# A change to a kernel

A Trainium2 kernel in raw Bass. Each change is traced through the code before it is run; then its result is given, and at the end why.

## The inputs

From the reference program:

~~~python
kernel_name = 'mk_perceiver_d2_seqx_r2_dd84e4'
~~~

The reference program's inputs, by name, type and shape:

~~~text
x: float32 [1, 512, 512]
ctx_1024: float32 [1, 8192, 512]
pos_BxS2: int32 [1, 8192]
mask_Bx1xSxS2_ik1: int32 [1, 1, 512, 8192]
L0_xattn_Wv: float32 [32, 32]
L0_xattn_Wk: float32 [32, 32]
L0_xattn_Wq: float32 [32, 32]
L0_xattn_Wo: float32 [512, 512]
L0_xattn_bo: float32 [512]
L0_attn_in_proj_w: float32 [512, 2048]
L0_attn_conv_w: float32 [1024, 4]
L0_attn_conv_b: float32 [1024]
L0_attn_x_proj_w: float32 [1024, 64]
L0_attn_dt_proj_w: float32 [32, 1024]
L0_attn_dt_proj_b: float32 [1024]
L0_attn_A_log: float32 [1024, 16]
L0_attn_D: float32 [1024]
L0_attn_out_proj_w: float32 [1024, 512]
L0_attn_ln_g: float32 [512]
L0_attn_ln_b: float32 [512]
L0_ffn_gate_w: float32 [8, 512]
L0_ffn_gate_bias: float32 [8]
L0_ffn_Wu: float32 [8, 2048, 512]
L0_ffn_bu: float32 [8, 2048]
L0_ffn_Wd: float32 [8, 512, 2048]
L0_ffn_bd: float32 [8, 512]
L0_ffn_sWu: float32 [2048, 512]
L0_ffn_sbu: float32 [2048]
L0_ffn_sWd: float32 [512, 2048]
L0_ffn_sbd: float32 [512]
L1_xattn_Wq: float32 [512, 512]
L1_xattn_Wk: float32 [512, 512]
L1_xattn_Wv: float32 [512, 512]
L1_xattn_Wo: float32 [512, 512]
L1_xattn_bo: float32 [512]
L1_attn_slope_rate: float32 [8, 1, 1]
L1_attn_qkvu_w: float32 [2048, 512]
L1_attn_qkvu_b: float32 [2048]
L1_attn_out_w: float32 [512, 512]
L1_attn_out_b: float32 [512]
L1_attn_theta: float32 [8, 1, 64]
L1_ffn_w_qkv: float32 [512, 1536]
L1_ffn_w_o: float32 [512, 512]
L1_ffn_g1: float32 [512]
L1_ffn_b1: float32 [512]
L1_ffn_wg: float32 [512, 8]
L1_ffn_w1: float32 [8, 512, 2048]
L1_ffn_bb1: float32 [8, 2048]
L1_ffn_w2: float32 [8, 2048, 512]
L1_ffn_bb2: float32 [8, 512]
L1_ffn_g2: float32 [512]
L1_ffn_b2: float32 [512]
~~~

## The kernel

This version passes the check below. Parts that the changes do not touch are left out, as marked.

~~~python
from contextlib import ExitStack
import concourse.bass as bass
from concourse import mybir
F32 = mybir.dt.float32
F32R = mybir.dt.float32r
BF16 = mybir.dt.bfloat16
F8 = mybir.dt.float8e4
I32 = mybir.dt.int32
ALU = mybir.AluOpType
ACT = mybir.ActivationFunctionType
AXIS_X = mybir.AxisListType.X
P = 128
T = 512
D = 512
S2 = 8192
TT = T // P
DT = D // P
H = 16
DH = D // H
E = 8
FF = 2048
BIG = 2.0 ** 67
NEG_BIG = -BIG
# ... lines 24 to 28 left out
QROWS = 3 * DH
NCH = H * NKC
DIN = 1024
NST = 16
DTR = 32
GT = DIN // P
NH = 4
# ... lines 36 to 38 left out
NU = FF // (FU * P)
# ... lines 40 to 44 left out
        self.ctx = ctx
# ... lines 46 to 51 left out
        self.xnT = self.sbuf(ctx, "xnT", [P, DT, T], F32)
        self.psum = ctx.enter_context(nc.psum_tensor("psum", [P, 8, 512], F32))
    def bank(self, n):
        return self.psum[:, n, :]
    def sbuf(self, ctx, name, shape, dt):
        self.ntmp += 1
        return ctx.enter_context(self.nc.sbuf_tensor(f"{name}_{self.ntmp}", shape, dt))
    def sem(self, name, keep=False):
        self.ntmp += 1
        s = self.nc.alloc_semaphore(name=f"{name}_{self.ntmp}")
        if not keep:
            self.live.append(s)
        return s
    def clear_old(self, e):
        for s in self.old:
            e.sem_clear(s)
        self.cleared, self.old = self.old, []
    def block_over(self):
        for s in self.cleared:
            self.nc.release_semaphore(s)
        self.cleared, self.old, self.live = [], self.live, []
    def dram(self, name, shape):
        return self.nc.dram_tensor(name, shape, F32, kind="Internal").ap()
def matmuls(e, out, terms, start=True, stop=True):
    ins = None
    for n, (lhsT, rhs) in enumerate(terms):
        ins = e.matmul(out, lhsT, rhs, start=start and n == 0, stop=stop and n == len(terms) - 1)
    return ins
# ... lines 80 to 85 left out
        def _(e):
            e.dma_start(k.x[:], k.i["x"].rearrange("o (i p) d -> p (o i) d", p=P)).then_inc(s_x, 16)
            e.wait_ge(s_x, 16)
            k.clear_old(e)
        @block.gpsimd
        def _(e):
            e.memset(k.ident[:], 0.0).then_inc(s_zero, 1)
            e.memset(k.ident_big[:], 0.0).then_inc(s_zero, 1)
            e.memset(k.ones[:], 1.0)
            e.wait_ge(s_zero, 2)
            e.affine_select(out=k.ident[:], in_=k.ident[:], compare_op=ALU.not_equal, fill=1.0, base=0,
                            pattern=[[-1, P]], channel_multiplier=1)
            e.affine_select(out=k.ident_big[:], in_=k.ident_big[:], compare_op=ALU.not_equal, fill=BIG, base=0,
                            pattern=[[-1, P]], channel_multiplier=1)
# ... lines 100 to 113 left out
        self.s_xT = k.sem("s_ln_xT")
    def dve_variance(self, v, src):
        for i in range(TT):
            v.bn_stats(self.stats[:, i, :], src[:, i, :]).then_inc(self.s_stats, 1)
        for i in range(TT):
            v.wait_ge(self.s_stats, i + 1)
            v.bn_aggr(self.mv[:, i, :], self.stats[:, i, :]).then_inc(self.s_stats, 1)
        v.wait_ge(self.s_stats, 2 * TT)
        v.tensor_scalar(self.rstd[:], self.mv[:, :, 1], 1e-5, None, ALU.add).then_inc(self.s_var, 1)
    def act_root(self, a):
        a.wait_ge(self.s_var, 1)
        a.activation(self.rstd[:], self.rstd[:], ACT.Sqrt).then_inc(self.s_root, 1)
    def dve_rows(self, v, dst, src):
        v.wait_ge(self.s_root, 1)
        v.reciprocal(self.rstd[:], self.rstd[:]).then_inc(self.s_rec, 1)
        v.wait_ge(self.s_rec, 1)
        for i in range(TT):
            v.tensor_scalar(dst[:, i, :], src[:, i, :], self.mv[:, i, 0:1], self.rstd[:, i:i + 1], ALU.subtract,
                            ALU.mult).then_inc(self.s_rows, 1)
# ... lines 133 to 143 left out
    def pe_turn(self, p, src):
        p.wait_ge(self.s_rows, TT)
        for c in range(DT):
            if c >= 2:
                p.wait_ge(self.s_xT, c - 1)
            for i in range(TT):
                ins = p.transpose(self.k.bank(c % 2)[:, i * P:(i + 1) * P], src[:, i, c * P:(c + 1) * P],
                                  self.k.ident[:])
            ins.then_inc(self.s_turned, 1)
    def dve_turned(self, v, dst, gain=None):
        for c in range(DT):
            v.wait_ge(self.s_turned, c + 1)
            if gain is None:
                v.tensor_copy(dst[:, c, :], self.k.bank(c % 2)).then_inc(self.s_xT, 1)
            else:
                v.tensor_scalar(dst[:, c, :], self.k.bank(c % 2), gain[:, 0, c:c + 1], gain[:, 1, c:c + 1],
                                ALU.mult, ALU.add).then_inc(self.s_xT, 1)
# ... lines 161 to 165 left out
    k.k0 = [k.dram(f"k0_{n}", [D, S2]) for n in ("hi", "lo")]
    k.k1 = [k.dram(f"k1_{n}", [D, S2]) for n in ("hi", "lo")]
    k.v1 = k.dram("v1_heads", [H, P, KT * DH])
# ... lines 169 to 176 left out
        norm = Norm(k, ctx)
# ... lines 178 to 187 left out
        s_vmm, s_vcp = k.sem("s_v_mm"), k.sem("s_v_copied")
# ... lines 189 to 192 left out
        k0 = [t.rearrange("(k p) n -> p k n", p=P) for t in k.k0]
        k1 = [t.rearrange("(k p) n -> p k n", p=P) for t in k.k1]
        v1 = k.v1.rearrange("h p n -> p h n")
# ... lines 196 to 277 left out
            def _(e):
                e.memset(m4, 0.0).then_inc(s_clear, 1)
                kept.pool(e, norm)
# ... lines 281 to 302 left out
                def split(s):
                    b = s % 2
                    e.wait_ge(s_raw[b], 16 * (s // 2 + 1))
                    if s >= 2:
                        e.wait_ge(s_vmm, VT * (s - 1))
                        e.wait_ge(s_k0[b], 32 * (s // 2))
                    e.tensor_copy(cx[b][0][:], raw[b][:]).then_inc(s_cxhi, 1)
                    e.wait_ge(s_cxhi, s + 1)
                    e.tensor_tensor(cx[b][1][:], raw[b][:], cx[b][0][:].bitcast(F32), ALU.subtract).then_inc(s_cxlo, 1)
# ... lines 312 to 339 left out
PAIRS = KT // 2
# ... lines 341 to 357 left out
        self.bank, self.user_before = {}, {}
# ... lines 359 to 375 left out
        self.bank[user], self.user_before[user] = n, self.user[n]
# ... lines 377 to 400 left out
        self.k, self.bias, self.rows = k, bias, rows
# ... lines 402 to 420 left out
        at = self.parts.start
        self.part = [prob[:, at + 2 * n:at + 2 * n + 2, :, :].rearrange("p n a t -> p (n a) t").bitcast(F32R) for n in range(2)]
        self.s_mm, self.s_hi, self.s_lo = k.sem("s_q_mm"), k.sem("s_q_hi"), k.sem("s_q_lo")
# ... lines 424 to 433 left out
        rows = slice(h * DH, (h + 1) * DH)
        for g, part in enumerate((0, 1, 0)):
# ... lines 436 to 470 left out
        self.xn = prob[:, 8:10, :, :].rearrange("p n a t -> p (n a) t")
        self.norm = Norm(k, ctx)
# ... lines 473 to 484 left out
        ins = e.matmul(self.k.bank(self.banks[c]), self.wq[:, d, c * P:(c + 1) * P], self.k.xnT[:, d, :], start=d == 0,
                       stop=d == DT - 1)
# ... lines 487 to 531 left out
    q_stack = [k.sbuf(ctx, "q_stack", [QROWS + 2, T], F32R) for _ in range(n_q)]
# ... lines 533 to 550 left out
    s_top, s_topT, s_mhi, s_mlo = k.sem("s_top"), k.sem("s_top_turned"), k.sem("s_m_hi"), k.sem("s_m_lo")
    s_score, s_exp, s_wave = k.sem("s_score"), k.sem("s_exp"), k.sem("s_wave")
# ... lines 553 to 556 left out
    s_osb, s_head, s_att, s_rec = k.sem("s_o_sb"), k.sem("s_head_out"), k.sem("s_att"), k.sem("s_den_rec")
# ... lines 558 to 571 left out
        kind, n = banks.user_before[kind, n]
# ... lines 573 to 1022 left out
        xn = k.sbuf(ctx, "xn", [P, TT, D], F32)
# ... lines 1024 to 1028 left out
        first, second = Norm(k, ctx), Norm(k, ctx)
        s_w = [k.sem("s_in_proj") for _ in range(DT)]
# ... lines 1031 to 1039 left out
            def _(e):
                for c in range(DT):
                    e.dma_start(w[:, c, :], k.i["L0_attn_in_proj_w"][c * P:(c + 1) * P, :]).then_inc(s_w[c], 16)
                e.dma_start(col[:, 0, :], k.i["L0_attn_ln_gC"]).then_inc(s_c, 16)
                e.dma_start(col[:, 1, :], k.i["L0_attn_ln_bC"]).then_inc(s_c, 16)
                e.dma_start(cw[:], k.i["L0_attn_conv_w"].rearrange("(k p) n -> p k n", p=P)).then_inc(s_c, 16)
                e.dma_start(cb[:], k.i["L0_attn_conv_bC"]).then_inc(s_c, 16)
                for dst, src in ((w_steps.xp, k.i["L0_attn_x_proj_w"].rearrange("(k p) n -> p k n", p=P)),
                                 (w_steps.dtw, k.i["L0_attn_dt_proj_w"]), (w_steps.dtb, k.i["L0_attn_dt_proj_bC"]),
                                 (w_steps.dcol, k.i["L0_attn_DC"]),
                                 (w_steps.a, k.i["L0_attn_A_log"].rearrange("(k p) n -> p k n", p=P))):
                    e.dma_start(dst[:], src).then_inc(s_steps, 16)
                k.clear_old(e)
                e.wait_ge(s_steps, 80)
            @block.gpsimd
            def _(e):
                for c in range(DT - 1):
                    e.wait_ge(s_whi, c + 1)
                    e.tensor_tensor(w_part[1][:, c, :], w[:, c, :], w_part[0][:, c, :].bitcast(F32), ALU.subtract
                                    ).then_inc(s_wlo, 1)
                for b in range(3):
                    e.memset(up[b][:, 0:PAD], 0.0).then_inc(s_pad, 1)
# ... lines 1062 to 1149 left out
    rows = DTR + 2 * NST
# ... lines 1151 to 1187 left out
            def _(e):
                e.wait_ge(s_dbc, 1)
                e.dma_start(bc_rows.rearrange("(n t) -> n t", t=T), dbc[DTR:, :]).then_inc(s_rows, 16)
                e.wait_ge(s_rows, 16)
                for g in range(per):
                    for n, done in enumerate((s_b, s_c)):
                        at = (n * NST + g * NH) * T
                        e.dma_start(spread[n][:, g * NH:(g + 1) * NH, :].rearrange("p n t -> p (n t)"),
                                    bc_rows[at:at + NH * T].partition_broadcast(P)).then_inc(done[g], 16)
                e.dma_start(k.xnT[:], out_w[:, 0:DT, :]).then_inc(s_half, 16)
                k.clear_old(e)
# ... lines 1199 to 1312 left out
def l0_scan(k):
# ... lines 1314 to 1316 left out
    with ExitStack() as outer:
# ... lines 1318 to 1323 left out
        with ExitStack() as ctx:
            w = k.sbuf(ctx, "out_proj", [P, GT - DT, D], F32)
            s_w, s_mm, s_x = k.sem("s_out_w"), k.sem("s_out_mm"), k.sem("s_x_added")
            with nc.Block() as block:
                @block.sync
                def _(e):
                    e.dma_start(w[:], out_w[:, DT:, :]).then_inc(s_w, 16)
                    k.clear_old(e)
                @block.tensor
                def _(e):
                    e.wait_ge(s_half, 16)
                    e.wait_ge(s_w, 16)
                    for i in range(TT):
                        rows = slice(i * P, (i + 1) * P)
                        matmuls(e, k.bank(i), [(zs[:, c, rows], k.xnT[:, c, :]) for c in range(DT)] +
                                [(zs[:, c, rows], w[:, c - DT, :]) for c in range(DT, GT)]).then_inc(s_mm, 1)
                @block.vector
                def _(e):
                    for i in range(TT):
                        e.wait_ge(s_mm, i + 1)
                        e.tensor_tensor(k.x[:, i, :], k.x[:, i, :], k.bank(i), ALU.add).then_inc(s_x, 1)
# ... lines 1345 to 1347 left out
GRP = 4
# ... lines 1349 to 1361 left out
ORDER = chunk_order()
# ... lines 1363 to 1369 left out
class Router:
# ... lines 1371 to 1373 left out
        self.before = k.sbuf(tmp, "before", [P, E, E], F32)
# ... lines 1375 to 1386 left out
        self.first = k.sbuf(tmp, "spill_first", [P, E], F32)
        self.spread = k.sbuf(tmp, "spread", [P, E, E], F32)
        self.at = k.sbuf(tmp, "slot_of_expert", [P, TT, E], F32)
# ... lines 1390 to 1401 left out
    def pool(self, g):
# ... lines 1403 to 1409 left out
        g.affine_select(out=self.before[:], in_=self.before[:], compare_op=ALU.is_gt, fill=0.0, base=0,
                        pattern=[[1, E], [-1, E]], channel_multiplier=0).then_inc(self.s_const, 1)
        g.affine_select(out=self.tri[:], in_=self.tri[:], compare_op=ALU.is_gt, fill=0.0, base=0,
                        pattern=[[1, P]], channel_multiplier=-1).then_inc(self.s_const, 1)
# ... lines 1414 to 1457 left out
        rows = [P, TT, E]
# ... lines 1459 to 1498 left out
        sel, st, n, rows = self.sel, self.s_step, self.steps, [P, TT, E]
# ... lines 1500 to 1553 left out
        self.k, self.cols, self.down_b = k, cols, down_b
        self.up = k.dram(f"up_bias_{k.ntmp}", [2, E, FF])
        self.down = k.dram(f"down_bias_{k.ntmp}", [2, E, D])
        self.part = [k.sbuf(tmp, f"up_bias_{n}", [P, P], F32R) for n in ("hi", "lo")]
        self.down_part = [k.sbuf(tmp, f"down_bias_{n}", [E, D], F32R) for n in ("hi", "lo")]
        self.s_mm, self.s_hi, self.s_lo = k.sem("s_bias_mm"), k.sem("s_bias_hi"), k.sem("s_bias_lo")
# ... lines 1560 to 1582 left out
        self.src, self.part = src, part
        self.s_hi, self.s_lo = k.sem("s_rows_hi"), k.sem("s_rows_lo")
# ... lines 1585 to 1593 left out
    def __init__(self, k, ctx, loaded, split, raw=()):
        self.loaded, self.split = loaded, split
        self.raw = [*raw] + [k.sbuf(ctx, "weight_raw", [P, FU, D], F32) for _ in range(RAW - len(raw))]
        self.hi = [k.sbuf(ctx, "weight_hi", [P, FU, D], F32R) for _ in range(RING)]
        self.lo = [k.sbuf(ctx, "weight_lo", [P, FU, D], F32R) for _ in range(RING)]
# ... lines 1599 to 1634 left out
class SlotRows:
    def __init__(self, k, ctx, rows, route, early, first, spare):
        self.k, self.rows, self.route, self.early, self.spare = k, rows, route, early, spare
# ... lines 1638 to 1644 left out
    def bank(self, g, n):
        if g > 0:
            return self.k.bank(6 + n % 2)
        return self.k.bank((6, 7, 4, 5, 6, 7, 4, 5)[n] if self.early else (6 + n) % 8)
# ... lines 1649 to 1655 left out
    def dve_pick(self, e, g, i):
        at = TT * g + i
# ... lines 1658 to 1666 left out
    def pe(self, e, g, n):
        c, part = divmod(n, 2)
        at = 2 * DT * g + n
# ... lines 1670 to 1683 left out
def sparse_experts(k, ctx, slots, route, bias, biases, weights, up_w, down_w, func, acc, spare):
# ... lines 1685 to 1692 left out
    hi, lo, s_wlo = weights.hi, weights.lo, weights.s_wlo
# ... lines 1694 to 1700 left out
    s_gelu, s_turn, s_hhi, s_hlo = k.sem("s_hidden"), k.sem("s_turned"), k.sem("s_h_hi"), k.sem("s_h_lo")
# ... lines 1702 to 1709 left out
    with nc.Block() as block:
        @block.sync
        def _(e):
# ... lines 1713 to 1728 left out
            for q, (kind, s) in enumerate(ORDER):
                b, u = divmod(s, NU)
                src = (up_w, down_w)[kind]
# ... lines 1732 to 1740 left out
        def _(e):
            for b in range(NBLK - 1):
                e.wait_ge(s_y, b + 1)
                e.dma_start(y_all[b * P:(b + 1) * P, :], y_sb[b % 2]).then_inc(s_stored[b % 2], 16)
            for n in range(2):
                e.wait_ge(s_stored[n], 16 * ((NBLK - n) // 2))
            e.wait_ge(s_kept, 6)
            for i in range(TT):
                for m in range(2):
                    e.indirect_dma_start(back(2 * i + m), None, y_all,
                                         bass.IndirectOffsetOnAxis(ap=kept_i[m][:, i:i + 1], axis=0)
                                         ).then_inc(s_back[2 * i + m], 16)
        @block.tensor
        def _(e):
# ... lines 1755 to 1798 left out
            for s in range(UNITS + 2):
# ... lines 1800 to 1805 left out
                g, at = divmod(s, GRP * NU)
# ... lines 1807 to 1818 left out
        def _(e):
# ... lines 1820 to 1843 left out
            for s in range(UNITS + 2):
# ... lines 1845 to 1853 left out
                g, at = divmod(s, GRP * NU)
# ... lines 1855 to 1860 left out
        def _(e):
# ... lines 1862 to 1891 left out
            for s in range(UNITS + 1):
# ... lines 1893 to 1897 left out
                g, at = divmod(s, GRP * NU)
# ... lines 1899 to 1916 left out
class SharedExpert:
    def __init__(self, k, ctx, up_w, down_w, up_b, down_b, acc, func, scale, tiles, x_part):
        self.k, self.up_w, self.down_w, self.up_b, self.down_b = k, up_w, down_w, up_b, down_b
        self.acc, self.func, self.scale = acc, func, scale
# ... lines 1921 to 1923 left out
        self.part = [[[tiles.hi[2 * b + n], tiles.lo[2 * b + n]] for n in range(2)] for b in range(2)]
# ... lines 1925 to 1991 left out
    def pe_down(self, e, s):
# ... lines 1993 to 1997 left out
        for i in range(TT):
            cols = slice(i * P, (i + 1) * P)
# ... lines 2000 to 2027 left out
def l0_experts(k):
    with ExitStack() as outer:
        xn = k.sbuf(outer, "xn", [P, TT, D], F32)
# ... lines 2031 to 2034 left out
        rows = Rows(k, xn, x_part)
        first = [k.sbuf(outer, f"x_then_slot_x_{n}", [P, DT, T], F32R)[:] for n in ("hi", "lo")]
        slots = SlotRows(k, outer, rows, to, True, first, xn)
        with ExitStack() as ctx:
            cols = k.sbuf(ctx, "up_b", [P, P], F32)
# ... lines 2040 to 2046 left out
            bias = BiasRows(k, ctx, cols, down_b[:])
            ex = SharedExpert(k, ctx, k.i["L0_ffn_sWu"], k.i["L0_ffn_sWd"], up_b, shared_b[:], k.x, ACT.Gelu, 0.1,
                              weights, first)
            s_w = k.sem("s_moe0")
            with k.nc.Block() as block:
                @block.sync
                def _(e):
# ... lines 2054 to 2062 left out
                    for q in range(weights.loaded):
                        kind, s = ORDER[q]
# ... lines 2065 to 2068 left out
                def _(e):
                    route.pool(e)
                    biases.pool(e)
                    e.wait_ge(s_w, 96)
                    ex.pool(e, norm.s_rows)
                    e.wait_ge(rows.s_lo, TT)
                    slots.pool(e)
# ... lines 2076 to 2149 left out
def l1_linear(k):
    nc, i = k.nc, k.i
    with ExitStack() as ctx:
# ... lines 2153 to 2168 left out
        block = k.sbuf(ctx, "head_blocks", [P, P], F32)
# ... lines 2170 to 2172 left out
        part = k.sbuf(ctx, "kv_sums", [P, 3, 2, P], F32)
        state = [k.sbuf(ctx, "state", [P, 2, TT, P], F32) for _ in range(2)]
        rs = k.sbuf(ctx, "rs", [P, TT], F32)
        xn = k.sbuf(ctx, "xn_then_gated", [P, TT, D], F32)
        gated, sq = xn, turns
        later = ["u0", "q2", "k2", "q3", "k3", "u1", "u2", "u3"]
        norm = Norm(k, ctx)
        s_c, s_pairs = k.sem("s_linc"), k.sem("s_pairs")
        s_w = {n: k.sem("s_linw_" + n) for n in w}
        s_tril, s_idx, s_block, s_xb = k.sem("s_tril"), k.sem("s_idx"), k.sem("s_head_blocks"), k.sem("s_x_plus_b")
        s_latemm, s_late, s_vmm, s_v = k.sem("s_late_mm"), k.sem("s_late"), k.sem("s_v_mm"), k.sem("s_v")
        s_base, s_ang, s_tab, s_decay = k.sem("s_base_angle"), k.sem("s_angle"), k.sem("s_tab"), k.sem("s_decay")
        s_qkmm, s_silu, s_qk = k.sem("s_qk_mm"), k.sem("s_qk_silu"), k.sem("s_qk")
# ... lines 2186 to 2199 left out
        with nc.Block() as blk:
# ... lines 2201 to 2217 left out
            def _(e):
# ... lines 2219 to 2222 left out
                e.affine_select(out=tril[:], in_=tril[:], compare_op=ALU.is_ge, fill=0.0, base=0, pattern=[[1, P]],
                                channel_multiplier=-1).then_inc(s_tril, 1)
# ... lines 2225 to 2236 left out
            def _(e):
# ... lines 2238 to 2281 left out
                def project_later(name):
                    at = later.index(name)
                    if at > 0:
                        e.wait_ge(s_late, at)
                    kind, m = name[0], int(name[1])
# ... lines 2287 to 2291 left out
                for c in range(2):
                    for n, name in enumerate("qk"):
                        e.wait_ge(s_w[name], 16 * DT)
                        if c > 0:
                            e.wait_ge(s_silu, n + 1)
                        matmuls(e, k.bank(n), [(w[name][:, d, chunk(c)], k.xnT[:, d, :]) for d in range(DT)]
                                ).then_inc(s_qkmm, 1)
                e.wait_ge(s_w["v"], 16)
                for m in range(TT):
                    matmuls(e, k.bank(2 + m), [(k.xnT[:, d, chunk(m)], w["v"][:, d, :]) for d in range(DT)]
                            ).then_inc(s_vmm, 1)
# ... lines 2303 to 2329 left out
                e.wait_ge(s_w["o"], 16)
# ... lines 2331 to 2341 left out
            def _(e):
                norm.act_root(e)
                e.wait_ge(s_c, n_c)
                for ab in range(2):
                    e.activation(pairs3[head(ab), :, :], heads3[head(ab), :, ab::2], ACT.Copy).then_inc(s_pairs, 1)
                for ab in range(2):
                    e.activation(slope_c[head(ab), :], slope[head(ab), ab::2], ACT.Exp).then_inc(s_decay, 1)
                e.wait_ge(s_tril, 2)
                for h in range(LH):
                    e.activation(decay[:, h, :], tril[:], ACT.Exp, scale=slope[:, h:h + 1]).then_inc(s_decay, 1)
                e.wait_ge(s_pairs, 2)
                for c in range(2):
                    for n, dst in enumerate((q, kk)):
                        e.wait_ge(s_qkmm, 2 * c + n + 1)
                        e.activation(dst[:, 0, c, :], k.bank(n), ACT.Silu, bias=bqk[:, n, c:c + 1]).then_inc(s_silu, 1)
# ... lines 2357 to 2359 left out
                def take_later(name):
                    kind, m = name[0], int(name[1])
                    e.wait_ge(s_latemm, later.index(name) + 1)
                    if kind == "u":
                        e.activation(uT[:, m, :], k.bank(7), ACT.Identity, bias=bu[:, m:m + 1]).then_inc(s_late, 1)
                    else:
                        n = "qk".index(kind)
                        e.activation((q, kk)[n][:, 0, m, :], k.bank(7), ACT.Silu, bias=bqk[:, n, m:m + 1]).then_inc(s_late, 1)
                def key_rows(c):
                    for n in range(2):
# ... lines 2370 to 2372 left out
                        e.activation(kt[c % 2][:, n, :, :], by_chunk(k.bank(n)), ACT.Copy).then_inc(s_kt, 1)
# ... lines 2374 to 2395 left out
            def _(e):
                def tables():
                    base = tab[:, 1, :, :]
# ... lines 2399 to 2401 left out
                    for n, shift in enumerate((PI / 2, 0.0)):
                        ang = tab[:, n, :, :]
                        at = 8 * n
                        if n > 0:
                            e.wait_ge(s_ang, at)
                        e.tensor_scalar(turns[:], base, 1 / (2 * PI), shift / (2 * PI), ALU.mult, ALU.add
                                        ).then_inc(s_ang, 1)
                        e.wait_ge(s_ang, at + 1)
                        e.tensor_scalar(turns[:], turns[:], MAGIC, None, ALU.add).then_inc(s_ang, 1)
                        e.wait_ge(s_ang, at + 2)
                        e.tensor_scalar(turns[:], turns[:], MAGIC, None, ALU.subtract).then_inc(s_ang, 1)
                        for m, c in enumerate((C1, C2, C3)):
                            e.wait_ge(s_ang, at + 3 + m)
                            e.scalar_tensor_tensor(out=ang, in0=turns[:], scalar=-c, in1=base if m == 0 else ang,
                                                   op0=ALU.mult, op1=ALU.add).then_inc(s_ang, 1)
                        e.wait_ge(s_ang, at + 6)
                        e.tensor_scalar(ang, ang, shift, PI, ALU.add, ALU.min).then_inc(s_ang, 1)
                        e.wait_ge(s_ang, at + 7)
                        e.tensor_scalar(ang, ang, -PI, None, ALU.max).then_inc(s_ang, 1)
                def turned(c):
                    for m, (kind, buf) in enumerate((("k", kk), ("q", q))):
                        if c < 2:
                            e.wait_ge(s_silu, 2 * c + 2 - m)
                        else:
                            e.wait_ge(s_late, later.index(f"{kind}{c}") + 1)
# ... lines 2427 to 2437 left out
                def states(c):
# ... lines 2439 to 2445 left out
                    first, last, three = (part[:, n, :, :] for n in range(3))
# ... lines 2447 to 2451 left out
                    e.tensor_tensor(first, kv0, kv1, ALU.add).then_inc(s_state, 1)
                    e.tensor_tensor(last, kv2, kv3, ALU.add).then_inc(s_state, 1)
                    e.wait_ge(s_state, 7 * c + 2)
                    e.tensor_tensor(three, first, kv2, ALU.add).then_inc(s_state, 1)
# ... lines 2456 to 2458 left out
                    e.scalar_tensor_tensor(out=to[2], in0=first, scalar=ex, in1=kv3, op0=ALU.mult, op1=ALU.add
# ... lines 2460 to 2462 left out
                norm.dve_variance(e, k.x)
                norm.dve_rows(e, xn, k.x)
                norm.dve_turned(e, k.xnT)
# ... lines 2466 to 2470 left out
                for m in range(TT):
                    e.wait_ge(s_vmm, m + 1)
# ... lines 2473 to 2477 left out
                for c in range(DT):
# ... lines 2479 to 2484 left out
                    e.wait_ge(s_late, later.index(f"u{c}") + 1)
                    e.tensor_tensor(gated[:, c, :], k.bank(6), uT[:, c, :], ALU.mult).then_inc(s_o, 1)
                e.wait_ge(s_ss, 1)
                e.tensor_scalar(rs[:], k.bank(2)[:, 0:TT], 1.0 / D, 1e-6, ALU.mult, ALU.add).then_inc(s_rs, 1)
                e.wait_ge(s_root, 1)
                e.reciprocal(rs[:], rs[:]).then_inc(s_rs, 1)
                e.wait_ge(s_rs, 2)
                for m in range(TT):
                    e.wait_ge(s_proj, m + 1)
                    e.wait_ge(s_xb, TT)
                    e.scalar_tensor_tensor(out=k.x[:, m, :], in0=k.bank((0, 1, 4, 5)[m]), scalar=rs[:, m:m + 1],
                                           in1=k.x[:, m, :], op0=ALU.mult, op1=ALU.add).then_inc(s_x, 1)
# ... lines 2497 to 2635 stand in the diff
                    e.tensor_tensor_reduce(out=s_sb[n % NS][:, 0:width], in0=k.bank(n % 3)[:, 0:width],
                                           in1=causal[:, off:off + width], scale=1.0, scalar=-3.0e38, op0=ALU.add,
                                           op1=ALU.max, accum_out=t1).then_inc(s_top, 1)
# ... lines 2639 to 2677 stand in the diff
    with ExitStack() as outer:
        vectors = k.sbuf(outer, "g1_b1_b2_down_b", [P, FU, D], F32)
        gains, down_b = [vectors[:, n, :] for n in range(3)], vectors[0:E, 3, :]
        wo = k.sbuf(outer, "w_o", [P, DT, D], F32)
        xn = k.sbuf(outer, "xn", [P, TT, D], F32)
        gw = k.sbuf(outer, "gate_w", [P, DT, E], F32)
        cols = k.sbuf(outer, "up_b", [P, P], F32)
        s_wo, s_small = k.sem("s_ffn_wo", keep=True), k.sem("s_ffn_small", keep=True)
        loads = [(wo[:], i["L1_ffn_w_o"].rearrange("(k p) n -> p k n", p=P), s_wo),
                 (gw[:], i["L1_ffn_wg"].rearrange("(k p) n -> p k n", p=P), s_small),
                 (cols[:], i["L1_ffn_bb1C"], s_small), (down_b, i["L1_ffn_bb2"], s_small)]
# ... lines 2689 to 2699 stand in the diff
        with ExitStack() as ctx:
            norm = Norm(k, ctx)
            route = Router(k, ctx, to, gw, None, True)
            bias = BiasRows(k, ctx, cols, down_b)
            s_proj, s_o, s_xb = k.sem("s_o_mm"), k.sem("s_o_added"), k.sem("s_x_plus_b2")
            with nc.Block() as block:
                @block.sync
                def _(e):
                    bias.sp(e)
                    biases.sp_first(e, bias)
                    k.clear_old(e)
                @block.gpsimd
                def _(e):
                    biases.pool(e)
                    route.pool(e)
                    e.wait_ge(norm.s_rows, TT)
                    slots.pool(e)
                @block.tensor
                def _(e):
                    e.wait_ge(s_wo, 16)
                    for m in range(TT):
                        matmuls(e, k.bank(2 + m), [(k.xnT[:, c, m * P:(m + 1) * P], wo[:, c, :]) for c in range(DT)]
                                ).then_inc(s_proj, 1)
                    e.wait_ge(s_small, 7 * 16)
                    bias.pe(e)
                    norm.pe_turn(e, hh)
                    e.wait_ge(norm.s_xT, DT)
                    route.pe_logits(e)
                    route.pe_count(e)
                @block.scalar
                def _(e):
                    e.wait_ge(s_small, 7 * 16)
                    bias.act(e)
                    norm.act_root(e)
                    e.wait_ge(norm.s_rows, TT)
                    rows.act(e)
                    route.act(e)
                @block.vector
                def _(e):
                    for m in range(TT):
                        e.wait_ge(s_proj, m + 1)
                        e.tensor_tensor(xn[:, m, :], xn[:, m, :], k.bank(2 + m), ALU.add).then_inc(s_o, 1)
                    e.wait_ge(s_o, TT)
                    e.wait_ge(s_small, 7 * 16)
                    norm.dve_variance(e, xn)
                    norm.dve_rows_gained(e, hh, xn, gains[0], lambda m: gains[1])
                    norm.dve_turned(e, k.xnT)
                    bias.dve(e)
# ... lines 2748 to 2752 left out
            k.block_over()
        with ExitStack() as ctx:
            weights = ExpertWeights(k, ctx, 0, 0, (wo, vectors))
            sparse_experts(k, ctx, slots, to, bias, biases, weights, i["L1_ffn_w1"], i["L1_ffn_w2"], ACT.Gelu_apprx_tanh, hh,
                           k.xnT)
def l1_ffn(k):
    nc, i = k.nc, k.i
    with ExitStack() as outer:
        hh = k.sbuf(outer, "h", [P, TT, D], F32)
        gain2 = k.sbuf(outer, "g2", [P, D], F32)
        x_part = [k.sbuf(outer, f"h_rows_{n}", [P, TT, D], F32R) for n in ("hi", "lo")]
        to = Routes(k, outer)
        causal_and_experts(k, hh, gain2, x_part, to)
        last = Norm(k, outer)
        s_out = [k.sem("s_out") for _ in range(TT)]
        with nc.Block() as block:
            @block.vector
            def _(e):
                last.dve_variance(e, hh)
                last.dve_rows_gained(e, k.x, hh, gain2[:], lambda m: k.x[:, m, :])
            @block.scalar
            def _(e):
                last.act_root(e)
            @block.sync
            def _(e):
                rows = k.out.rearrange("o (i p) d -> p (o i) d", p=P)
                for m in range(TT):
                    e.wait_ge(last.s_rows, m + 1)
                    e.dma_start(rows[:, m, :], k.x[:, m, :]).then_inc(s_out[m], 16)
                for m in range(TT):
                    e.wait_ge(s_out[m], 16)
                k.clear_old(e)
# ... lines 2785 to 2804 left out
    ctx = a["ctx_1024"][0]
# ... lines 2806 to 2838 left out
def kernel(**inputs):
# ... lines 2840 to 2844 left out
    for name, value in _laid_out(inputs).items():
        value = np.ascontiguousarray(value)
        arrays["in_" + name] = value
        aps[name] = nc.dram_tensor("in_" + name, value.shape, mybir.dt.from_np(value.dtype),
                                   kind="ExternalInput").ap()
# ... lines 2850 to 2853 left out
~~~

## The check

Each version is built for the chip and then run in the instruction-level simulator with its race detector on. The run must end, and the outputs must be finite and agree with the reference within bounds. A version can fail by a data race, a semaphore race, a deadlock, NaN or inf, wrong values, a read of memory that it has not written, or a refusal by the build. The simulator fills memory that was never written with NaN and refuses most reads of bytes that still belong to an earlier tile.

## Change 1, to the kernel above

~~~diff
--- before.py
+++ after.py
@@ -2497,139 +2497,202 @@
         k.block_over()
 NG = 4
 NS, NB = 5, NG + 3
-def causal_projections(k, ctx, xn, v, stack, causal, loads):
+VALUE_BANK, PIECE_BANK = 6, 7
+CHUNKS = ["q0", "k0", "v0", "q1", "k1", "v1", "v2", "v3", "q2", "k2", "q3", "k3"]
+FRONT = 6
+PIECES_FROM = {"v2": 0, "v3": 5, "q2": 10, "k2": 16, "q3": 22, "k3": 28}
+def causal_attention(k, ctx, xn, loads):
     nc, i = k.nc, k.i
-    with ExitStack() as tmp:
-        w = k.sbuf(tmp, "w_qkv", [P, DT, 3 * D], F32)
-        qT = k.sbuf(tmp, "qT", [P, DT, T], F32)
-        kT = k.sbuf(tmp, "kT", [P, DT, T], F32)
-        part = [k.sbuf(tmp, n, [P, DT, T], F32R) for n in ("part_hi", "part_lo")]
-        norm = Norm(k, tmp)
-        s_w, s_causal, s_stack = k.sem("s_ffnw"), k.sem("s_causal"), k.sem("s_stack")
-        s_qkmm, s_qkcp, s_vmm, s_vcp = k.sem("s_qk_mm"), k.sem("s_qk_copied"), k.sem("s_v_mm"), k.sem("s_v_copied")
-        s_hi, s_lo = k.sem("s_part_hi"), k.sem("s_part_lo")
-        with nc.Block() as block:
-            @block.sync
-            def _(e):
-                e.dma_start(w[:], i["L1_ffn_w_qkv"].rearrange("(k p) n -> p k n", p=P)).then_inc(s_w, 16)
-                for dst, src, sem in loads:
-                    e.dma_start(dst, src).then_inc(sem, 16)
-                for n in range(2):
-                    e.wait_ge(s_lo, n + 1)
-                    for r, lo in enumerate(((0, 1, 0), (0, 0, 1))[n]):
-                        for g in range(4):
-                            e.dma_start(stack[n][r * DH:(r + 1) * DH, g, :, :].bitcast(F32),
-                                        part[lo][g * DH:(g + 1) * DH, :, :].bitcast(F32)).then_inc(s_stack, 16)
-                    e.wait_ge(s_stack, 12 * 16 * (n + 1))
-                k.clear_old(e)
-            @block.gpsimd
-            def _(e):
-                e.memset(causal[:], 0.0).then_inc(s_causal, 1)
-                e.wait_ge(s_causal, 1)
-                e.affine_select(out=causal[:], in_=causal[:], compare_op=ALU.is_ge, fill=NEG_BIG, base=(TT - 1) * P,
-                                pattern=[[-1, (TT - 1) * P + T]], channel_multiplier=1)
-            @block.tensor
-            def _(e):
-                norm.pe_turn(e, xn)
-                e.wait_ge(norm.s_xT, DT)
-                e.wait_ge(s_w, 16)
-                for n in range(2 * DT):
-                    if n >= 2:
-                        e.wait_ge(s_qkcp, n - 1)
-                    cols = slice(n * P, (n + 1) * P)
-                    matmuls(e, k.bank(2 + n % 2), [(w[:, c, cols], k.xnT[:, c, :]) for c in range(DT)]
-                            ).then_inc(s_qkmm, 1)
-                for m in range(TT):
-                    if m < 2:
-                        e.wait_ge(s_qkcp, 2 * DT - 1 + m)
-                    else:
-                        e.wait_ge(s_vcp, m - 1)
-                    matmuls(e, k.bank(2 + m % 2), [(k.xnT[:, c, m * P:(m + 1) * P], w[:, c, 2 * D:]) for c in range(DT)]
-                            ).then_inc(s_vmm, 1)
-            @block.scalar
-            def _(e):
-                norm.act_root(e)
-                for n in range(2 * DT):
-                    e.wait_ge(s_qkmm, n + 1)
-                    e.activation((qT, kT)[n // DT][:, n % DT, :], k.bank(2 + n % 2), ACT.Copy).then_inc(s_qkcp, 1)
-                for m in range(TT):
-                    e.wait_ge(s_vmm, m + 1)
-                    e.activation(v[:, m, :], k.bank(2 + m % 2), ACT.Copy).then_inc(s_vcp, 1)
-            @block.vector
-            def _(e):
-                norm.dve_variance(e, k.x)
-                norm.dve_rows(e, xn, k.x)
-                norm.dve_turned(e, k.xnT)
-                for n, dst in enumerate((qT, kT)):
-                    e.wait_ge(s_qkcp, DT * (n + 1))
-                    if n > 0:
-                        e.wait_ge(s_stack, 12 * 16)
-                    e.tensor_copy(part[0][:], dst[:]).then_inc(s_hi, 1)
-                    e.wait_ge(s_hi, n + 1)
-                    e.tensor_tensor(part[1][:], dst[:], part[0][:].bitcast(F32), ALU.subtract).then_inc(s_lo, 1)
-        k.block_over()
-def causal_heads(k, ctx, v, stack, causal):
-    nc = k.nc
+    w = k.sbuf(ctx, "w_qkv", [P, DT, 3 * D], F32)
+    v = k.sbuf(ctx, "v", [P, TT, D], F32)
+    part = {(kind, b): [k.sbuf(ctx, f"{kind}_{n}", [P, T], F32R) for n in ("hi", "lo")] for kind in "qk" for b in range(2)}
+    stack = {kind: k.sbuf(ctx, f"{kind}_stack", [QROWS, 2, NG, T], F32R) for kind in "qk"}
+    causal = k.sbuf(ctx, "causal", [P, (TT - 1) * P + T], F32)
     s_sb = [k.sbuf(ctx, "s", [P, T], F32) for _ in range(NS)]
     pT = [k.sbuf(ctx, "probT", [P, TT, P], F32) for _ in range(NB)]
+    att0 = k.sbuf(ctx, "att_first", [P, T], F32)
     top = k.sbuf(ctx, "top", [P, TT, H], F32)
     den = k.sbuf(ctx, "den", [P, TT, H], F32)
+    norm = Norm(k, ctx)
+    s_w, s_causal = k.sem("s_ffnw"), k.sem("s_causal")
+    s_cmm, s_chi, s_clo, s_free = k.sem("s_chunk_mm"), k.sem("s_chunk_hi"), k.sem("s_chunk_lo"), k.sem("s_v_copied")
+    s_stack, s_klow = [[k.sem(f"s_{n}") for _ in range(2)] for n in ("stack", "k_stack_low")]
     s_score, s_top, s_exp, s_div = k.sem("s_score"), k.sem("s_top"), k.sem("s_exp"), k.sem("s_divided")
     s_turn, s_tdve, s_tact = k.sem("s_turned"), k.sem("s_probT_dve"), k.sem("s_probT_act")
-    s_val, s_att = k.sem("s_values"), k.sem("s_att")
+    s_val, s_att, s_moved = k.sem("s_values"), k.sem("s_att"), k.sem("s_att_moved")
     scale = DH ** -0.5
-    todo = [(i, h) for i in range(TT) for h in range(H)]
-    N = len(todo)
+    units = [(c, m, g) for c in range(DT) for m in range(TT) for g in range(NG)]
+    N = len(units)
+    of_qk, of_v = [c for c in CHUNKS if c[0] != "v"], [c for c in CHUNKS if c[0] == "v"]
+    def chunk_bank(name):
+        at = CHUNKS.index(name)
+        return (PIECE_BANK, VALUE_BANK)[at % 2] if at < FRONT else PIECE_BANK
+    def chunk_taken(name):
+        return (s_free, of_v.index(name) + 1) if name[0] == "v" else (s_clo, of_qk.index(name) + 1)
+    def bank_before(name):
+        return next((c for c in reversed(CHUNKS[:CHUNKS.index(name)]) if chunk_bank(c) == chunk_bank(name)), None)
+    def wait_for_stack(e, c):
+        e.wait_ge(s_stack[c % 2], 5 * NG * 16 * (c // 2 + 1))
+        e.wait_ge(s_klow[c % 2], NG * 16 * (c // 2 + 1))
+    def finished(n, after):
+        return [name for name, first in PIECES_FROM.items() if first + DT - 1 + after == n]
     def copied(n):
         return (s_tdve, n // 4 + 1) if n % 4 == 0 else (s_tact, n - n // 4)
+    def stack_rows(e, kind, c, rows, done):
+        e.wait_ge(s_clo, of_qk.index(f"{kind}{c}") + 1)
+        if c >= 2:
+            e.wait_ge(s_score, NG * TT * (c - 1))
+        for r in rows:
+            lo = {"q": (0, 1, 0), "k": (0, 0, 1)}[kind][r]
+            for g in range(NG):
+                e.dma_start(stack[kind][r * DH:(r + 1) * DH, c % 2, g, :].bitcast(F32),
+                            part[kind, c % 2][lo][g * DH:(g + 1) * DH, :].bitcast(F32)).then_inc(done[c % 2], 16)
     with nc.Block() as block:
         @block.sync
         def _(e):
+            e.dma_start(w[:], i["L1_ffn_w_qkv"].rearrange("(k p) n -> p k n", p=P)).then_inc(s_w, 16)
+            for dst, src, sem in loads:
+                e.dma_start(dst, src).then_inc(sem, 16)
             k.clear_old(e)
+            for c in range(DT):
+                stack_rows(e, "q", c, (0, 1, 2), s_stack)
+                stack_rows(e, "k", c, (0, 1), s_stack)
+            for b in range(2):
+                e.wait_ge(s_stack[b], 5 * NG * 16 * 2)
+        @block.gpsimd
+        def _(e):
+            e.memset(causal[:], 0.0).then_inc(s_causal, 1)
+            e.wait_ge(s_causal, 1)
+            e.affine_select(out=causal[:], in_=causal[:], compare_op=ALU.is_ge, fill=NEG_BIG, base=(TT - 1) * P,
+                            pattern=[[-1, (TT - 1) * P + T]], channel_multiplier=1).then_inc(s_causal, 1)
+            for c in range(DT):
+                stack_rows(e, "k", c, (2,), s_klow)
+            e.wait_ge(s_cmm, len(CHUNKS))
+            e.wait_ge(s_att, 1)
+            e.tensor_copy(k.xnT[:, 0, :], att0[:]).then_inc(s_moved, 1)
         @block.tensor
         def _(e):
+            def piece(name, d):
+                kind, m = name[0], int(name[1])
+                if d == 0 and bank_before(name) is not None:
+                    e.wait_ge(*chunk_taken(bank_before(name)))
+                rows = slice(m * P, (m + 1) * P)
+                if kind == "v":
+                    lhsT, rhs = k.xnT[:, d, rows], w[:, d, 2 * D:]
+                else:
+                    first = "qk".index(kind) * D + m * P
+                    lhsT, rhs = w[:, d, first:first + P], k.xnT[:, d, :]
+                ins = e.matmul(k.bank(chunk_bank(name)), lhsT, rhs, start=d == 0, stop=d == DT - 1)
+                if d == DT - 1:
+                    ins.then_inc(s_cmm, 1)
             def scores(n):
-                i, h = todo[n]
-                width = (i + 1) * P
+                c, m, g = units[n]
+                width = (m + 1) * P
+                if m == 0 and g == 0:
+                    wait_for_stack(e, c)
                 if n >= 3:
                     e.wait_ge(s_top, 2 * (n - 3) + 1)
-                e.matmul(k.bank(n % 3)[:, 0:width], stack[0][:, h % 4, h // 4, i * P:(i + 1) * P],
-                         stack[1][:, h % 4, h // 4, 0:width], start=True, stop=True).then_inc(s_score, 1)
+                e.matmul(k.bank(n % 3)[:, 0:width], stack["q"][:, c % 2, g, m * P:(m + 1) * P],
+                         stack["k"][:, c % 2, g, 0:width], start=True, stop=True).then_inc(s_score, 1)
             def turn(n):
-                i, h = todo[n]
+                m = units[n][1]
                 e.wait_ge(s_div, 2 * n + 2)
                 if n >= 3:
                     e.wait_ge(*copied(n - 3))
-                for m in range(i + 1):
-                    ins = e.transpose(k.bank(3 + n % 3)[:, m * P:(m + 1) * P], s_sb[n % NS][:, m * P:(m + 1) * P],
+                for a in range(m + 1):
+                    ins = e.transpose(k.bank(3 + n % 3)[:, a * P:(a + 1) * P], s_sb[n % NS][:, a * P:(a + 1) * P],
                                       k.ident[:])
                 ins.then_inc(s_turn, 1)
             def values(n):
-                i, h = todo[n]
-                out = k.bank(6 + i % 2)[:, (h // NG) * P:(h // NG + 1) * P]
+                c, m, _ = units[n]
+                out = k.bank(VALUE_BANK)[:, m * P:(m + 1) * P]
                 for g in range(NG):
                     e.wait_ge(*copied(n + g))
-                if i >= 2 and h == 0:
-                    e.wait_ge(s_att, i - 1)
-                for m in range(i + 1):
+                e.wait_ge(s_free, m + 1)
+                if m == 0 and c == 0:
+                    e.wait_ge(*chunk_taken(CHUNKS[FRONT - 1]))
+                if m == 0 and c > 0:
+                    e.wait_ge(s_att, c)
+                for a in range(m + 1):
                     for g in range(NG):
-                        ins = e.matmul(out[g * DH:(g + 1) * DH, :], v[:, m, (h + g) * DH:(h + g + 1) * DH],
-                                       pT[(n + g) % NB][:, m, :], start=m == 0, stop=m == i, skip_group_check=True)
+                        h = NG * c + g
+                        ins = e.matmul(out[g * DH:(g + 1) * DH, :], v[:, a, h * DH:(h + 1) * DH],
+                                       pT[(n + g) % NB][:, a, :], start=a == 0, stop=a == m, skip_group_check=True)
                 ins.then_inc(s_val, 1)
+            norm.pe_turn(e, xn)
+            e.wait_ge(norm.s_xT, DT)
+            e.wait_ge(s_w, 16)
+            for name in CHUNKS[:FRONT]:
+                for d in range(DT):
+                    piece(name, d)
             for n in range(N + 5):
                 if n < N:
                     scores(n)
                 if 3 <= n <= N + 2:
                     turn(n - 3)
+                for name, first in PIECES_FROM.items():
+                    if first <= n < first + DT:
+                        piece(name, n - first)
                 if n >= 5 and (n - 5) % NG == NG - 1:
                     values(n - 5 - (NG - 1))
+        @block.scalar
+        def _(e):
+            def take(name):
+                kind, m = name[0], int(name[1])
+                e.wait_ge(s_cmm, CHUNKS.index(name) + 1)
+                if kind == "v":
+                    e.activation(v[:, m, :], k.bank(chunk_bank(name)), ACT.Copy).then_inc(s_free, 1)
+                    return
+                if m >= 2:
+                    wait_for_stack(e, m - 2)
+                e.activation(part[kind, m % 2][0][:], k.bank(chunk_bank(name)), ACT.Copy).then_inc(s_chi, 1)
+            norm.act_root(e)
+            for name in CHUNKS[:FRONT]:
+                take(name)
+            for n in range(N + 5):
+                if n < N:
+                    c, m, g = units[n]
+                    h = NG * c + g
+                    s, t1 = s_sb[n % NS][:, 0:(m + 1) * P], top[:, m, h:h + 1]
+                    e.wait_ge(s_top, 2 * n + 2)
+                    e.activation(s, s, ACT.Exp, scale=scale, bias=t1, accum_out=den[:, m, h:h + 1]).then_inc(s_exp, 1)
+                for name in finished(n, 1):
+                    take(name)
+                if 3 <= n <= N + 2 and (n - 3) % 4 != 0:
+                    t = n - 3
+                    m = units[t][1]
+                    e.wait_ge(s_turn, t + 1)
+                    if t >= NB:
+                        e.wait_ge(s_val, (t - NB) // NG + 1)
+                    e.activation(pT[t % NB][:, 0:m + 1, :], k.bank(3 + t % 3)[:, 0:(m + 1) * P].rearrange(
+                        "p (k q) -> p k q", q=P), ACT.Copy).then_inc(s_tact, 1)
+                if n >= 5 and (n - 5) % (NG * TT) == NG * TT - 1:
+                    c = (n - 5) // (NG * TT)
+                    e.wait_ge(s_val, TT * (c + 1))
+                    if c == 1:
+                        e.wait_ge(s_cmm, len(CHUNKS))
+                    e.activation(k.xnT[:, c, :] if c else att0[:], k.bank(VALUE_BANK), ACT.Copy).then_inc(s_att, 1)
         @block.vector
         def _(e):
+            def split(name):
+                kind, m = name[0], int(name[1])
+                if kind == "v":
+                    return
+                hi, lo = part[kind, m % 2]
+                e.wait_ge(s_chi, of_qk.index(name) + 1)
+                e.tensor_tensor(lo[:], k.bank(chunk_bank(name)), hi[:].bitcast(F32), ALU.subtract).then_inc(s_clo, 1)
+            norm.dve_variance(e, k.x)
+            norm.dve_rows(e, xn, k.x)
+            norm.dve_turned(e, k.xnT)
+            for name in CHUNKS[:FRONT]:
+                split(name)
+            e.wait_ge(s_causal, 2)
             for n in range(N + 5):
                 if n < N:
-                    i, h = todo[n]
-                    width, off = (i + 1) * P, (TT - 1 - i) * P
-                    t1 = top[:, i, h:h + 1]
+                    c, m, g = units[n]
+                    h = NG * c + g
+                    width, off = (m + 1) * P, (TT - 1 - m) * P
+                    t1 = top[:, m, h:h + 1]
                     e.wait_ge(s_score, n + 1)
                     if n >= NS:
                         e.wait_ge(s_turn, n - NS + 1)
@@ -2639,39 +2702,23 @@
                     e.wait_ge(s_top, 2 * n + 1)
                     e.tensor_scalar(t1, t1, -scale, None, ALU.mult).then_inc(s_top, 1)
                 if 1 <= n <= N:
-                    i, h = todo[n - 1]
-                    s, d1 = s_sb[(n - 1) % NS][:, 0:(i + 1) * P], den[:, i, h:h + 1]
+                    c, m, g = units[n - 1]
+                    h = NG * c + g
+                    s, d1 = s_sb[(n - 1) % NS][:, 0:(m + 1) * P], den[:, m, h:h + 1]
                     e.wait_ge(s_exp, n)
                     e.reciprocal(d1, d1).then_inc(s_div, 1)
                     e.wait_ge(s_div, 2 * n - 1)
                     e.tensor_scalar(s, s, d1, None, ALU.mult).then_inc(s_div, 1)
+                for name in finished(n, 2):
+                    split(name)
                 if 3 <= n <= N + 2 and (n - 3) % 4 == 0:
-                    m, (i, h) = n - 3, todo[n - 3]
-                    e.wait_ge(s_turn, m + 1)
-                    if m >= NB:
-                        e.wait_ge(s_val, (m - NB) // NG + 1)
-                    e.tensor_copy(pT[m % NB][:, 0:i + 1, :], k.bank(3 + m % 3)[:, 0:(i + 1) * P].rearrange(
+                    t = n - 3
+                    m = units[t][1]
+                    e.wait_ge(s_turn, t + 1)
+                    if t >= NB:
+                        e.wait_ge(s_val, (t - NB) // NG + 1)
+                    e.tensor_copy(pT[t % NB][:, 0:m + 1, :], k.bank(3 + t % 3)[:, 0:(m + 1) * P].rearrange(
                         "p (k q) -> p k q", q=P)).then_inc(s_tdve, 1)
-        @block.scalar
-        def _(e):
-            for n in range(N + 5):
-                if n < N:
-                    i, h = todo[n]
-                    s, t1 = s_sb[n % NS][:, 0:(i + 1) * P], top[:, i, h:h + 1]
-                    e.wait_ge(s_top, 2 * n + 2)
-                    e.activation(s, s, ACT.Exp, scale=scale, bias=t1, accum_out=den[:, i, h:h + 1]).then_inc(s_exp, 1)
-                if 3 <= n <= N + 2 and (n - 3) % 4 != 0:
-                    m, (i, h) = n - 3, todo[n - 3]
-                    e.wait_ge(s_turn, m + 1)
-                    if m >= NB:
-                        e.wait_ge(s_val, (m - NB) // NG + 1)
-                    e.activation(pT[m % NB][:, 0:i + 1, :], k.bank(3 + m % 3)[:, 0:(i + 1) * P].rearrange(
-                        "p (k q) -> p k q", q=P), ACT.Copy).then_inc(s_tact, 1)
-                if n >= 5 and (n - 5) % H == H - 1:
-                    i = (n - 5) // H
-                    e.wait_ge(s_val, (H // NG) * (i + 1))
-                    e.activation(k.xnT[:, :, i * P:(i + 1) * P], k.bank(6 + i % 2).rearrange("p (c q) -> p c q", q=P),
-                                 ACT.Copy).then_inc(s_att, 1)
     k.block_over()
 def causal_and_experts(k, hh, gain2, x_part, to):
     nc, i = k.nc, k.i
@@ -2689,11 +2736,7 @@
         loads += [(g, i["L1_ffn_" + key].partition_broadcast(P), s_small)
                   for g, key in zip((*gains, gain2[:]), ("g1", "b1", "b2", "g2"))]
         with ExitStack() as ctx:
-            v = k.sbuf(ctx, "v", [P, TT, D], F32)
-            stack = [k.sbuf(ctx, n, [QROWS, 4, DT, T], F32R) for n in ("q_stack", "k_stack")]
-            causal = k.sbuf(ctx, "causal", [P, (TT - 1) * P + T], F32)
-            causal_projections(k, ctx, xn, v, stack, causal, loads)
-            causal_heads(k, ctx, v, stack, causal)
+            causal_attention(k, ctx, xn, loads)
         biases = ExpertBiases(k, outer)
         rows = Rows(k, hh, x_part)
         slots = SlotRows(k, outer, rows, to, False, [k.sbuf(outer, f"slot_x_{n}", [P, DT, D], F32R)[:] for n in ("hi", "lo")], xn)
~~~

### Trace

1. Hunks, in order.
 - Constants VALUE_BANK 6, PIECE_BANK 7, CHUNKS (12 names), FRONT 6 and PIECES_FROM are added.
 - causal_projections and causal_heads become one function and one Block. Stacks shrink to [96, 2, 4, 512], part becomes eight [P, T] tiles, and att0 and the semaphores s_cmm, s_chi, s_clo, s_free, s_stack[2], s_klow[2], s_moved are new.
 - sync issues five rows of stack DMAs per chunk. gpsimd issues the sixth and copies att0 into xnT.
 - tensor projects six chunks up front and six as interleaved pieces. Units are ordered (c, m, g), and values go to bank 6.
 - scalar writes v and the hi parts. vector writes the lo parts straight from PSUM.
 - The caller drops its v, stack and causal allocations.

2. Space. Before, at the projections: v 8 KiB, stacks 64, causal 3.5, w 24, qT and kT 16, parts 16, so 131.5 KiB plus Norm. After: w 24, v 8, parts 16, stacks 32, causal 3.5, s 10, pT 14, att0 2, top and den 0.5, so 110 KiB plus Norm. It shrinks.

3. Front banks. `(PIECE_BANK, VALUE_BANK)[at % 2]` gives q0→7, k0→6, v0→7, q1→6, k1→7, v1→6. `bank_before` gives v0 after q0 (s_clo 1), q1 after k0 (s_clo 2), k1 after v0 (s_free 1) and v1 after q1 (s_clo 3). For a q or k chunk scalar reads the bank and increments s_chi. Vector waits `e.wait_ge(s_chi, of_qk.index(name) + 1)` before reading the same bank. The two readers and the next PE write are therefore serialized, as the bank × quadrant collision rule in the Trainium skill's PSUM page requires. Scalar's take order is CHUNKS and vector's is its q/k subset, so both counters match their indices.

4. Interleaved pieces run at n = 0–3 (v2), 5–8 (v3), 10–13 (q2), 16–19 (k2), 22–25 (q3), 28–31 (k3). Scalar takes them at first+4 and vector splits at first+5. Can these waits lock?
 - v2 waits s_clo 4, reached by vector's front loop.
 - v3 at n=5 needs s_free 3, given by scalar at n=4 after exp(4), which needs only score 4.
 - q2 at n=10 needs s_free 4, given by scalar at n=9.
 - k2 at n=16 needs s_clo 5, given by vector at n=15. That split needs scalar's take at n=14, which needs s_cmm 9 from PE at n=13.
 - k3 at n=28 needs s_clo 7 from vector at n=27.
 Each producer sits in an earlier PE iteration, so no cycle forms here.

5. An open group in bank 7 spans transposes and scores in banks 0–5 and values in bank 6. The PSUM page of the Trainium skill says a first_mm matmul clears bits only in its own bank, so bank 7 keeps accumulating. In values, each g owns its 32-partition quadrant and `start=a == 0` opens one m column range after the previous m has finished. Clearing bits leaves finished data in place.

6. Stacks. Per chunk sync issues 12 q plus 8 k DMAs: 20 × 16 = 320 = `5 * NG * 16`. gpsimd issues 4 × 16 = 64 = `NG * 16`. Could increments of chunk 2 fill a wait for chunk 0? Chunk 2 DMAs wait s_clo 5 or more and `s_score >= 16`. Score 1 is issued after PE passed 320 and 64, and s_clo 5 follows scalar's `wait_for_stack(e, 0)` in take("q2"). All 20+4 DMAs have then landed. Chunk 3 against chunk 1 is the same with s_score 32 and take("q3"). The k2 take repeats an already met wait. This closes.

7. Part reuse. take("q2") overwrites the q0 hi part after that same wait, so all DMA reads are done, and those DMAs had waited s_clo, so vector's read of hi is done as well. Vector's lo write follows s_chi 5 and inherits this. For k2, s_klow[0] at 64 covers the third row group, which reads k lo. Stack overwrite: chunk 2 writes half 0 after 16 scores, which are exactly the c=0 units; chunk 3 writes half 1 after 32.

8. Progress at stack changes. PE n=32 needs chunk 2: split of k2 is at vector n=21 and score 16 has passed. PE n=48 needs chunk 3: split of k3 is at vector n=33 and score 32 has passed. gpsimd reaches its final copy after these and nobody waits on it inside the block.

9. Ring waits. turn(n-3) waits s_div 2(n-3)+2, given at vector iteration n-2. s_sb reuse waits turn(n-5), issued at PE n-2. pT reuse at t=7 waits s_val 1, issued at PE n=8, while scalar or vector reaches t=7 at n=10. At t=11 it is s_val 2 from PE n=12 against n=14. Values group G runs at n=4G+8 and needs copies up to unit 4G+3, made at iteration 4G+6. The last, G=15, is n=68, inside range(69).

10. Values operands. `e.wait_ge(s_free, m + 1)` covers v rows 0..m. For c=0, m=0, `chunk_taken("v1")` = s_free 2 frees bank 6 from its last front chunk. For c>0 the wait s_att c covers scalar's whole-bank read, made after s_val 4(c+1). Scalar reaches it at n=16c+20 and the next values group is at 16c+24.

11. xnT overwritten while still read? c=0 finishes at n=20, with q3 and k3 pieces outstanding, and goes to att0. For c=1 scalar is at n=36 and waits `s_cmm >= 12`. gpsimd waits s_cmm 12 and s_att 1 before writing xnT[:, 0, :]. The skill's TensorE page says matmuls complete in program order, so s_cmm 12 covers every xnT read. The earlier vector writes are ordered through norm.s_xT and PE. gpsimd touches only SBUF here.

12. The final copy increments s_moved with no waiter. Is it finished before the next block reads xnT? The passing kernel's l0_scan leaves s_x unwaited too, but that alone proves nothing. In the printed lines the old scalar copies into xnT likewise crossed to PE in the next Block with no semaphore wait there, which only works if the Block exit joins those two engines. The exit code itself is not printed.

13. Layout. Bank 6 holds partitions g·32 + channel and columns m·128 + token. It is copied to xnT[:, c, :], matching the out-projection reading of `k.xnT[:, c, m * P:(m + 1) * P]`. Head 4c+g is rows g·32 of chunk c. Weight columns are 0+128m, 512+128m and 1024 onward. The lo patterns are unchanged.

14. Operand legality. Vector's split has one PSUM and one SBUF input. Scalar Copy writes SBUF as F32R and lo subtracts the stored hi. The causal mask reaches s_causal 2 before vector reads it. Banks 0 and 1 are freed by norm.s_xT = 4.

15. Clearing. One clear_old and one block_over remain; s_wo and s_small have keep=True. All new semaphores go into the old list and are cleared one block later.

16. No fault was found. The riskiest accesses are the late attention writes into xnT, closed by `e.wait_ge(s_cmm, len(CHUNKS))`, and the double-buffered stack counts, closed by `wait_for_stack(e, m - 2)`. The residual doubt is the Block exit in step 12. The forecast is a pass.

Verdict before the run: it passes the check (chance of passing: 86 in 100).

### Result

The version passed the check. It also gave the right result on a Trainium2 chip.

## Why change 1 passed

A near version deadlocked:

~~~text
DeadlockException: Deadlock detected!
simulate(): machine quiescent with 11 timeline(s) still parked — deadlock:
  Core 0: PE waits for DVE, DVE waits for PE.
  Core 0: PE is stuck at I-38137 (Matmult, kernel.py:2585): s_chunk_lo_641 (Sem192) is 4 and must be >= 5. DVE I-39220 (TensorTensor, kernel.py:2683) would add 1, but comes 6 instructions after I-39211, where DVE is stuck; 3 more instructions would add to it.
  Core 0: DVE is stuck at I-39211 (EventSemaphore, just before kernel.py:2699): s_score_647 (Sem198) is 13 and must be >= 14. PE I-38152 (Matmult, kernel.py:2595) would add 1, but comes 11 instructions after I-38137, where PE is stuck; 50 more instructions would add to it.
[cut]
~~~

From that version to this one:

~~~diff
--- before.py
+++ after.py
@@ -2501,5 +2501,5 @@
 CHUNKS = ["q0", "k0", "v0", "q1", "k1", "v1", "v2", "v3", "q2", "k2", "q3", "k3"]
 FRONT = 6
-PIECES_FROM = {"v2": 0, "v3": 4, "q2": 8, "k2": 12, "q3": 20, "k3": 24}
+PIECES_FROM = {"v2": 0, "v3": 5, "q2": 10, "k2": 16, "q3": 22, "k3": 28}
 def causal_attention(k, ctx, xn, loads):
     nc, i = k.nc, k.i
~~~

The tightest place is bank 7, shared by the interleaved projection pieces. `if d == 0 and bank_before(name) is not None:` makes PE wait in its own stream until the preceding chunk has left the bank, while the engines that drain it need later scores from PE. A q or k chunk is drained by `for name in finished(n, 2):`, so vector splits it at iteration first + 5, after waiting `s_score` ≥ first + 6.

In the near version "q2" starts at 8 and is split at vector n=13, after `e.wait_ge(s_score, n + 1)`, which needs 14. "k2" starts at 12, where PE has issued 13 scores and waits for `s_clo` 5. The message shows exactly this: `s_chunk_lo` 4 needing 5, `s_score` 13 needing 14.

The passing line `"q2": 10, "k2": 16, "q3": 22, "k3": 28` puts the q2 split at n=15, needing score 16, which PE issues at its n=15, before k2's wait at n=16. The later pairs also stand 6 apart. After a v chunk only scalar's take at first + 4 is needed, so 5 is enough.

The deciding rule comes from the code and the message: each engine's stream blocks at its wait, so whatever drains a bank must need only scores issued before PE's wait.

The trace in hindsight. Step 4 decided it: it places q2's split at vector n=15, scalar's take at n=14 and the last q2 piece at PE n=13, all before k2's wait at n=16. These recount correctly.

Step 10 is false: "the wait s_att c covers scalar's whole-bank read, made after s_val 4(c+1)". The read that s_att c counts is that of chunk c-1, made after s_val 4c; its finding stands.

Step 12's Block exit is unprinted. The pass settles that doubt for the simulator, and the correct chip run is consistent with it. The space figures of step 2, 131.5 and 110 KiB plus Norm, recount correctly.

To carry over. When projection pieces are interleaved into a software pipeline and share one PSUM bank, compute for each piece the iteration at which the slowest engine drains the previous one, and check that this iteration needs only work PE has issued before the piece's wait.
